# A change to a kernel

A Trainium2 kernel in Tile. Each change is traced through the code before it is run; then its result is given, and at the end why.

## The inputs

From the reference program:

~~~python
kernel_name = 'mk_adaln_d2_jaxref_r8_5f5e69'
~~~

The reference program's inputs, by name, type and shape:

~~~text
L0_attn_X: float32 [32, 256, 128]
L0_attn_W_q: float32 [128, 128]
L0_attn_W_k: float32 [128, 128]
L0_attn_W_v: float32 [128, 128]
L0_attn_b_q: float32 [128]
L0_attn_b_k: float32 [128]
L0_attn_b_v: float32 [128]
L0_ffn_w_gate: float32 [352, 128]
L0_ffn_w_up: float32 [352, 128]
L0_ffn_w_down: float32 [128, 352]
L0_c: float32 [32, 128]
L0_wmod: float32 [128, 768]
L1_attn_qkv_kernel: float32 [128, 384]
L1_attn_qkv_bias: float32 [1, 384]
L1_ffn_gate_w: float32 [8, 128]
L1_ffn_w1: float32 [8, 128, 704]
L1_ffn_w2: float32 [8, 704, 128]
L1_ffn_w3: float32 [8, 128, 704]
L1_c: float32 [32, 128]
L1_wmod: float32 [128, 768]
~~~

## The kernel

This version passes the check below. Parts that the changes do not touch are left out, as marked.

~~~python
import math
from collections import deque
from contextlib import ExitStack
import concourse.bass as bass
import concourse.tile as tile
from concourse import mybir
from concourse.masks import make_identity
from concourse._compat import with_exitstack
F32 = mybir.dt.float32
BF16 = mybir.dt.bfloat16
I32 = mybir.dt.int32
U32 = mybir.dt.uint32
# ... lines 13 to 15 left out
PSUM = bass.MemoryType.PSUM
P = 128
D = 128
TPG = 4
GT = TPG * P
# ... lines 21 to 27 left out
def adaln_two_layers(ctx: ExitStack, tc: tile.TileContext, ins, out: bass.AP):
    nc = tc.nc
    X = ins["L0_attn_X"].flatten_outer_dims()
    NTOK = X.shape[0]
    NG = NTOK // GT
    NB = ins["L0_c"].shape[0]
# ... lines 34 to 41 left out
    NP = len(PAIRS)
    ST, HALF = 256, 128
# ... lines 44 to 47 left out
    TOKEN, WEIGHT, RES, GATE, ROW = D, D + 1, D + 3, 2 * D + 3, 3 * D + 3
    NONE = 1 << 20
    HEADS, G, C = 16, 16, 8
    HPT = P // HEADS
    NPOS = HEADS * G
    SCALE0 = 1.0 / math.sqrt(D)
    SCALE1 = 1.0 / math.sqrt(2.0 * D)
    const = ctx.enter_context(tc.tile_pool(name="const", bufs=1))
    xpool = ctx.enter_context(tc.tile_pool(name="xres", bufs=1))
    ln = ctx.enter_context(tc.tile_pool(name="ln", bufs=3))
    dram = ctx.enter_context(tc.tile_pool(name="dram", bufs=1, space=bass.MemoryType.DRAM))
# ... lines 59 to 66 left out
    mps = mod_in.enter_context(tc.tile_pool(name="modps", bufs=2, space=PSUM))
# ... lines 68 to 75 left out
    c_sb = [mod_load(f"c{l}", ins[f"L{l}_c"], [NB, D]) for l in range(2)]
    wmod_sb = [mod_load(f"wmod{l}", ins[f"L{l}_wmod"], [D, 6 * D]) for l in range(2)]
    xg = []
    for g in range(NG):
        xg.append(xpool.tile([P, TPG, D], F32, tag=f"x{g}", name=f"x{g}"))
    def load_x(g):
        nc.sync.dma_start(xg[g], X[g * GT : (g + 1) * GT, :].rearrange("(i p) d -> p i d", p=P))
# ... lines 83 to 86 left out
    bq = raw_load("bq", ins["L0_attn_b_q"].unsqueeze(1), [D, 1])
    bk = raw_load("bk", ins["L0_attn_b_k"].unsqueeze(1), [D, 1])
# ... lines 89 to 92 left out
    for which in ("gate", "up"):
# ... lines 94 to 99 left out
    for g in range(3, NG):
# ... lines 101 to 103 left out
    slots = dram.tile([ROWS, ROW], F32, name="slots")
    ident = const.tile([P, P], F32, tag="ident", name="ident")
    make_identity(nc, ident)
# ... lines 107 to 109 left out
    for l in range(2):
        sc = mp.tile([NB, D], F32, tag=f"sc{l}", name=f"sc{l}")
        nc.scalar.activation(sc, c_sb[l], AF.Silu)
        pt = mps.tile([P, 512], F32, tag="mps", name=f"mps_t{l}")
        nc.tensor.transpose(pt[:, :NB], sc, ident[:NB, :NB])
        scT = mp.tile([D, NB], F32, tag=f"scT{l}", name=f"scT{l}")
        nc.vector.tensor_copy(scT, pt[:, :NB])
        pm = mps.tile([P, 512], F32, tag="mps", name=f"mps_m{l}")
        for k in range(6):
            nc.tensor.matmul(
                pm[:, k * NB : (k + 1) * NB],
# ... lines 121 to 125 left out
        m = const.tile([D, 6, NB], F32, tag=f"mod{l}", name=f"mod{l}")
        nc.vector.tensor_copy(m.rearrange("p k b -> p (k b)"), pm[:, : 6 * NB])
        for k in (1, 4):
            nc.vector.tensor_scalar_add(m[:, k, :], m[:, k, :], 1.0)
        for k in (2, 5):
            mag = mp.tile([D, NB], F32, tag=f"mag{l}{k}", name=f"mag{l}{k}")
            nc.scalar.activation(mag, m[:, k, :], AF.Abs)
            nc.vector.tensor_scalar_max(mag, mag, 0.25)
            sgn = mp.tile([D, NB], F32, tag=f"sgn{l}{k}", name=f"sgn{l}{k}")
            nc.vector.tensor_scalar(sgn, m[:, k, :], 0.0, 2.0, ALU.is_ge, ALU.mult)
            nc.vector.scalar_tensor_tensor(m[:, k, :], sgn, -1.0, mag, ALU.add, ALU.mult)
        modT.append(m)
    mod_in.close()
    def moments(g, tag):
        x = xg[g]
        st = ln.tile([P, TPG, 6], F32, tag="st", name=f"st{tag}{g}")
        mv = ln.tile([P, TPG, 2], F32, tag="mv", name=f"mv{tag}{g}")
        for i in range(TPG):
# ... lines 144 to 149 stand in the diff
        nmean = ln.tile([P, TPG], F32, tag=f"nmean{tag}", name=f"nmean{tag}{g}")
        nc.gpsimd.tensor_tensor(nmean, mv[:, :, 0], rstd, ALU.mult)
        nc.gpsimd.tensor_scalar(nmean, nmean, -1.0, None, ALU.mult)
        return nmean, rstd
    def scaled(g, tag, nmean, rstd):
        x = xg[g]
        xn = ln.tile([P, TPG, D], F32, tag="xn", name=f"xn{tag}{g}")
        for i in range(TPG):
            nc.scalar.activation(
                xn[:, i, :], x[:, i, :], AF.Identity, bias=nmean[:, i : i + 1], scale=rstd[:, i : i + 1]
            )
        return xn
    def transposed(ps, src):
        for i in range(TPG):
            nc.tensor.transpose(ps[:, i * P : (i + 1) * P], src(i), ident)
    def modulated(dst, ps, mod, k, g):
        for h in range(2):
            b = 2 * g + h
            nc.scalar.activation(
                dst[:, h * 256 : (h + 1) * 256],
                ps[:, h * 256 : (h + 1) * 256],
                AF.Identity,
                bias=mod[:, k, b : b + 1],
                scale=mod[:, k + 1, b : b + 1],
            )
    def gated(dst, src, mod, k, g):
        for h in range(2):
            b = 2 * g + h
            nc.scalar.activation(
                dst[:, h * 256 : (h + 1) * 256],
                src[:, h * 256 : (h + 1) * 256],
                AF.Copy,
                scale=mod[:, k, b : b + 1],
            )
    def spread(ps, col):
        nc.tensor.transpose(ps, col.to_broadcast([D, P]), ident)
    with ExitStack() as ph:
        wsb = ph.enter_context(tc.tile_pool(name="b_w", bufs=1))
        empty = wsb.tile([P, ROW], F32, tag="empty", name="empty")
        nc.gpsimd.memset(empty, 0.0)
        nc.gpsimd.memset(empty[:, TOKEN : TOKEN + 1].bitcast(I32), NONE)
        for n in range(NP):
            nc.sync.dma_start(
                slots[n * NTOK : n * NTOK + ST, :].rearrange("(p n) c -> p n c", p=P),
                empty.unsqueeze(1).to_broadcast([P, ST // P, ROW]),
            )
        one = ph.enter_context(tc.tile_pool(name="ab_one", bufs=1))
        sb2 = ph.enter_context(tc.tile_pool(name="ab_sb2", bufs=2))
        sb3 = ph.enter_context(tc.tile_pool(name="ab_sb3", bufs=3))
        sb4 = ph.enter_context(tc.tile_pool(name="ab_sb4", bufs=4))
        ps = ph.enter_context(tc.tile_pool(name="ab_ps", bufs=3, space=PSUM))
        ps_s = ph.enter_context(tc.tile_pool(name="a_ps_s", bufs=2, space=PSUM))
        ps_h = ph.enter_context(tc.tile_pool(name="b_ps_h", bufs=1, space=PSUM))
        ps_g = ph.enter_context(tc.tile_pool(name="b_ps_g", bufs=1, space=PSUM))
        ps_u = ph.enter_context(tc.tile_pool(name="b_ps_u", bufs=1, space=PSUM))
# ... lines 205 to 207 left out
        def stats(tag, g):
            kept["stats" + tag, g] = moments(g, tag)
        def norm(tag, g):
            kept["xn" + tag, g] = scaled(g, tag, *kept.pop(("stats" + tag, g)))
        def turn(tag, g, k):
            xn = kept.pop(("xn" + tag, g))
            pt = ps.tile([P, 512], F32, tag="ps", name=f"{tag}_xt{g}")
            transposed(pt, lambda i: xn[:, i, :])
            hT = sb2.tile([D, GT], F32, tag=f"hT{tag}", name=f"{tag}_hT{g}")
            modulated(hT, pt, modT[0], k, g)
            kept["hT" + tag, g] = hT
        def residual(tag, g):
            po = kept.pop(("po" + tag, g))
            xf = xg[g].rearrange("p i d -> p (i d)")
# ... lines 222 to 224 left out
            po = ps.tile([P, 512], F32, tag="ps", name=f"{tag}_po{g}")
            transposed(po, lambda i: oT[:, i * P : (i + 1) * P])
            kept["po" + tag, g] = po
        def a_qk(g):
            hT = kept.pop(("hTa", g))
            pq = ps.tile([P, 512], F32, tag="ps", name=f"a_pq{g}")
# ... lines 231 to 233 left out
            pk = ps.tile([P, 512], F32, tag="ps", name=f"a_pk{g}")
# ... lines 235 to 238 left out
        def a_v(g):
            hT = kept["hTa", g]
            pv = ps.tile([P, TPG, D], F32, tag="ps", name=f"a_pv{g}")
# ... lines 242 to 273 left out
        def a_ratio(g, h):
            p, sm = kept["p", g, h]
            rs = sb4.tile([P, 2], F32, tag="rs", name=f"a_rs{g}_{h}")
            nc.vector.reciprocal(rs, sm)
            kept["p", g, h] = p, rs
        def a_probs(g, h):
            p, rs = kept["p", g, h]
            nc.gpsimd.tensor_tensor(p, p, rs.unsqueeze(2).to_broadcast([P, 2, 256]), ALU.mult)
        def a_turn_probs(g, h):
            p, _ = kept.pop(("p", g, h))
            pt = ps.tile([P, 2, 256], F32, tag="ps", name=f"a_pt{g}_{h}")
# ... lines 285 to 293 left out
            av = ps.tile([P, 512], F32, tag="ps", name=f"a_av{g}")
# ... lines 295 to 308 left out
        def fp4_rounding(pool, src, sc, n, p, tag, name):
            F = FP4_BLOCK
# ... lines 311 to 313 left out
            xn = pool.tile([p, n, F], F32, tag=f"xn{tag}", name=f"qx{name}")
# ... lines 315 to 330 left out
        wT = {which: wsb.tile([D, HID0], F32, tag=f"w{which}T", name=f"w{which}T") for which in ("gate", "up")}
# ... lines 332 to 350 left out
                    pw = ps.tile([P, 512], F32, tag="ps", name=f"b_pwd{ci}")
# ... lines 352 to 354 left out
            pw = ps.tile([P, 512], F32, tag="ps", name=f"b_pw{which}")
# ... lines 356 to 360 left out
        def b_tokens(g):
            hT = kept.pop(("hTb", g))
# ... lines 363 to 375 left out
        def b_turn(g):
            hq = kept.pop(("hq", g))
            pt = ps.tile([P, 512], F32, tag="ps", name=f"b_qt{g}")
            transposed(pt, lambda i: hq[:, i, :])
            hT = sb2.tile([D, GT], F32, tag="hqT", name=f"b_hqT{g}")
# ... lines 381 to 383 left out
        def b_gate(g, i):
            hT = kept["hqT", g]
            pg = ps_g.tile([P, 512], F32, tag="g", name=f"b_pg{g}_{i}")
            nc.tensor.matmul(pg[:, :HID0], lhsT=hT[:, i * P : (i + 1) * P], rhs=wT["gate"], start=True, stop=True)
# ... lines 388 to 390 left out
        def b_up(g, i):
            hT = kept["hqT", g]
            pu = ps_u.tile([P, 512], F32, tag="u", name=f"b_pu{g}_{i}")
            nc.tensor.matmul(pu[:, :HID0], lhsT=hT[:, i * P : (i + 1) * P], rhs=wT["up"], start=True, stop=True)
            kept["pu", g, i] = pu
        def b_product(g, i):
            nc.vector.tensor_tensor(
                kept["hh", g][:, i, :], kept.pop(("sl", g, i)), kept.pop(("pu", g, i))[:, :HID0], ALU.mult
            )
        def b_scale_h(g):
            kept.pop(("hqT", g))
            kept["sch", g] = fp4_scale(sb2, by_block(kept["hh", g]), NH, P, "h", f"h{g}")
        def b_round_h(g, k):
            if k == 0:
                hh, sc = kept.pop(("hh", g)), kept.pop(("sch", g))
                kept["rh", g] = fp4_rounding(one, by_block(hh), sc, NH, P, "h", f"h{g}")
            made = next(kept["rh", g])
            if k == 2:
                kept["rh", g] = made
        def b_restore_h(g):
            hq2 = sb2.tile([P, TPG, HID0], F32, tag="hq2", name=f"b_hq2{g}")
            fp4_restored(by_block(hq2), *kept.pop(("rh", g)), NH, P)
            kept["hq2", g] = hq2
        def b_turn_h(g, ci):
            c0, cn = HCH[ci]
            if ci == 0:
                kept["hq2T", g] = one.tile([P, len(HCH), GT], F32, tag="hq2T", name=f"b_hq2T{g}")
            hq2 = kept["hq2", g]
            pt = ps.tile([P, 512], F32, tag="ps", name=f"b_pt{g}_{ci}")
            transposed(pt[:cn, :], lambda i: hq2[:, i, c0 : c0 + cn])
            nc.scalar.copy(kept["hq2T", g][:cn, ci, :], pt[:cn, :])
        def b_down(g):
            kept.pop(("hq2", g))
            hq2T = kept.pop(("hq2T", g))
            py = ps.tile([P, 512], F32, tag="ps", name=f"b_py{g}")
# ... lines 426 to 430 left out
            oT = one.tile([D, GT], F32, tag="oTb", name=f"b_oT{g}")
            gated(oT, py, modT[0], 5, g)
            kept["oTb", g] = oT
        period = [
            (4, a_scores, 0), (4, a_scores, 1), (4, a_max, 0), (4, a_max, 1), (4, a_exp, 0), (4, a_exp, 1),
            (3, back, "a"), (3, residual, "a"), (3, stats, "b"), (5, a_v), (5, a_v_bias), (5, a_qk), (1, b_turn),
            (4, a_ratio, 0), (4, a_ratio, 1), (4, a_probs, 0), (4, a_probs, 1), (2, b_round_x), (2, b_restore_x),
            (1, b_gate, 0), (1, b_up, 0), (-1, b_turn_h, 0), (-1, b_turn_h, 1), (6, stats, "a"), (3, norm, "b"),
# ... lines 439 to 444 left out
        def take(step, lead, of, *more):
            g = step + lead
            if 0 <= g < NG:
                if of in (stats, norm, turn, residual, back):
                    of(more[0], g, *more[1:])
                else:
                    of(g, *more)
        with tc.manual_schedule(
            engines={mybir.EngineType.PE, mybir.EngineType.DVE, mybir.EngineType.Activation, mybir.EngineType.Pool}
        ):
            for t in range(-6, NG + 1):
                for lead, *piece in period:
                    take(t, lead, *piece)
                for of, ahead in ((turn_weights, 4), (quantise_weights, 5)):
                    if 0 <= t + ahead < 3:
                        of(("gate", "up", "down")[t + ahead])
    raw_in.close()
    dw = ctx.enter_context(tc.tile_pool(name="r_one", bufs=1))
    r_sb2 = ctx.enter_context(tc.tile_pool(name="r_sb2", bufs=2))
    r_rows = ctx.enter_context(tc.tile_pool(name="r_rows", bufs=5))
    r_ps = ctx.enter_context(tc.tile_pool(name="r_ps", bufs=1, space=PSUM))
    with ExitStack() as ph:
# ... lines 467 to 472 stand in the diff
        ps_o = ph.enter_context(tc.tile_pool(name="c_ps_o", bufs=1, space=PSUM))
        wr = dw.tile([NEXP, D], F32, tag="wr", name="wr")
        nc.sync.dma_start(wr, ins["L1_ffn_gate_w"])
        pw = ps.tile([P, 512], F32, tag="ps", name="d_pwr")
        nc.tensor.transpose(pw[:, :NEXP], wr, ident[:NEXP, :NEXP])
        wrT = dw.tile([D, NEXP], F32, tag="wrT", name="wrT")
        nc.vector.tensor_copy(wrT, pw[:, :NEXP])
        E = ACTIVE
        BATCHES = [list(range(b, min(b + 3, NG - 1))) for b in range(0, NG - 1, 3)] + [[NG - 1]]
        EARLY = BATCHES[-3][-1]
        NT = max(map(len, BATCHES)) * TPG
        later = dw.tile([P, NT, E], F32, tag="later", name="later")
        for e in range(E):
            nc.gpsimd.memset(later[:, :, e : e + 1], float(E - 1 - e))
        nxt = dw.tile([P, NP], F32, tag="nxt", name="nxt")
        for n in range(NP):
            nc.gpsimd.memset(nxt[:, n : n + 1], float(n * NTOK))
        before_f = dw.tile([P, P], F32, tag="before_f", name="before_f")
        nc.gpsimd.memset(before_f, 1.0)
        nc.gpsimd.affine_select(
            out=before_f, in_=before_f, compare_op=ALU.is_gt, fill=0.0, base=0,
            pattern=[[1, P]], channel_multiplier=-1,
# ... lines 495 to 499 left out
        gates = {}
        for k in (2, 5):
            gates[k] = dram.tile([NB, D], F32, name=f"gates{k}")
            pw = ps.tile([P, 512], F32, tag="ps", name=f"d_pgate{k}")
            nc.tensor.transpose(pw[:NB, :D], modT[1][:, k, :], ident)
            gateT = dw.tile([NB, D], F32, tag=f"gateT{k}", name=f"gateT{k}")
            nc.vector.tensor_copy(gateT, pw[:NB, :D])
            nc.sync.dma_start(gates[k][:, :], gateT)
        ones_b = dw.tile([P, P], BF16, tag="ones_b", name="ones_b")
        nc.gpsimd.memset(ones_b, 1.0)
        L = 32
        HR = L // 2
        B = 64
        NQ = NPOS // B
        NB2 = TPG // 2
        NU = NB2 * 2 * 2
        NBK = NB2 * 2 * NQ
        SEEN = [[(3, 0, 4 * B), (0, 4 * B, B)], [(2, 0, 3 * B), (1, 3 * B, 2 * B)]]
        SEES = [[(0, B, 4 * B), (3, 0, B)], [(1, 0, 3 * B), (2, 3 * B, 2 * B)]]
        W = 5 * B
        assert L * B == 2 * 2 * 2 * NPOS and P == 2 * B == 4 * L
        identb = one.tile([P, P], BF16, tag="identb", name="identb")
        nc.vector.tensor_copy(identb, ident)
        def column(name, pattern):
            row = one.tile([P, P], F32, tag="row", name=f"row_{name}")
            dims = {f"d{n}": k for n, (_, k) in enumerate(pattern)}
            nc.gpsimd.iota(
                row.rearrange("p (" + " ".join(dims) + ") -> p " + " ".join(dims), **dims), pattern=pattern, base=0,
                channel_multiplier=0, allow_small_or_imprecise_dtypes=True,
            )
            pw = ps.tile([P, 512], F32, tag="ps", name=f"c_col_{name}")
            nc.tensor.transpose(pw[:, :P], row, ident)
            col = one.tile([P, 1], F32, tag=f"col_{name}", name=f"col_{name}")
            nc.vector.tensor_copy(col, pw[:, 0:1])
            return col
        posq = column("pos", [[0, 2], [1, B]])
        which_h = column("h", [[0, 4], [1, 2], [0, HR]])
        half = one.tile([P, 2], F32, tag="half", name="half")
        nc.vector.tensor_copy(half[:, 1:2], which_h)
        nc.vector.tensor_scalar(half[:, 0:1], which_h, -1.0, 1.0, ALU.mult, ALU.add)
        posk = one.tile([P, B], F32, tag="posk", name="posk")
        nc.gpsimd.iota(posk, pattern=[[1, B]], base=0, channel_multiplier=0, allow_small_or_imprecise_dtypes=True)
        mask_q = one.tile([P, 2, B], BF16, tag="mask_q", name="mask_q")
        for j in range(2):
            nc.vector.tensor_scalar(mask_q[:, j, :], posk, posq, MASKED, ALU.is_gt, ALU.mult)
        toks = []
        for i in range(2):
            t = one.tile([P, 3, G, L], F32, tag=f"tok{i}", name=f"tok{i}")
            nc.gpsimd.memset(t, 0.0)
            for col in (C, HR + C):
                nc.gpsimd.memset(t[:, 1:3, :, col : col + 1], 1.0)
# ... lines 551 to 561 stand in the diff
            transposed(pt, lambda i: m["xn"][:, i, :])
            m["hT"] = one.tile([D, GT], F32, tag="hT", name=f"c_hT{g}")
            modulated(m["hT"], pt, modT[1], 0, g)
        def c_qkv(g, i):
            m = made[g]
            j, h = divmod(i, 2)
            pq = ps.tile([P, 512], F32, tag="ps", name=f"c_pq{g}_{i}")
            nc.tensor.matmul(
                pq[:, : 3 * D], lhsT=m["hT"][:, i * P : (i + 1) * P], rhs=wqkv, start=True, stop=True
            )
            nc.vector.tensor_tensor(
                toks[j].rearrange("p t g c -> p g t c")[:, :, :, h * HR : h * HR + C], split(pq[:, : 3 * D]), split(bqkv), ALU.add
            )
        def c_rows(g, j, t):
            m = made[g]
            if t == 0:
                if j == 0:
                    m["q"] = sb3.tile([P, NB2, 2 * NPOS], F32, tag="q", name=f"c_q{g}")
# ... lines 580 to 587 stand in the diff
            for h in range(2):
                nc.scalar.activation(
                    qx[:, :, h, :], m["q"][:, j, :].rearrange("p (b n) -> p b n", n=B), AF.Copy, scale=half[:, h : h + 1]
                )
        def c_apart_k(g, j):
            m = made[g]
            kx = m["kx", j] = sb5.tile([P, 2 * NPOS, 2], F32, tag="kx", name=f"c_kx{g}_{j}")
            for h in range(2):
# ... lines 596 to 611 stand in the diff
                nc.tensor.transpose(pt[:, b, :], vx[:, at : at + P], ident)
            nc.scalar.copy(m["vT", j][:, NQ * e : NQ * (e + 1), :, :].rearrange("p j l c -> p j (l c)"), pt)
        def maxima(u):
            g, n = u
            j, e, sub = n // 4, n // 2 % 2, n % 2
            qx, k = made[g]["qx", j], made[g]["k", j]
            if n == 0:
                outs["mx", g] = sb2.tile([P, NU, 4, 5], F32, tag="mx", name=f"c_mx{g}")
            mx = outs["mx", g]
            s = [ps_s.tile([P, 2, 512], F32, tag="s", name=f"c_s{g}_{n}_{x}") for x in range(2)]
            for x, (b, at, w) in enumerate(SEEN[sub]):
                for lane in range(4):
                    rows = slice(lane * L, (lane + 1) * L)
                    nc.tensor.matmul(
                        s[lane // 2][:, lane % 2, at : at + w],
                        lhsT=qx[rows, NQ * e + b, :, :].rearrange("p h n -> p (h n)"),
                        rhs=k[rows, e * NPOS : e * NPOS + w], start=(x == 0), stop=False,
                    )
            for lane in range(4):
                to = s[lane // 2][:, lane % 2, 0:W].rearrange("p (b n) -> p b n", n=B)
                nc.tensor.matmul(
                    to[:, 3:5, :] if sub == 0 else to[:, 2:5:2, :], lhsT=identb, rhs=mask_q, start=False, stop=True,
                )
            for x in range(2):
                nc.vector.tensor_reduce(
                    mx[:, n, 2 * x : 2 * x + 2, :],
                    s[x][:, :, 0:W].rearrange("p l (b n) -> p l b n", n=B),
                    AX.X, ALU.max, negate=True,
                )
        def gather_maxima(g):
            mx = outs.pop(("mx", g)).rearrange("p (u s) l b -> p s u l b", s=2)
            m = sb2.tile([P, 4, NU // 2, NQ], F32, tag="m", name=f"c_m{g}")
            to = lambda b: m.rearrange("p l u b -> p b u l")[:, b, :, :]
            nc.vector.tensor_reduce(to(3), mx[:, 0, :, :, 0:4], AX.X, ALU.min)
            nc.vector.tensor_copy(to(0), mx[:, 0, :, :, 4])
            nc.vector.tensor_reduce(to(2), mx[:, 1, :, :, 0:3], AX.X, ALU.min)
            nc.vector.tensor_tensor(to(1), mx[:, 1, :, :, 3], mx[:, 1, :, :, 4], ALU.min)
# ... lines 649 to 657 stand in the diff
                for h in range(2):
                    row = lane * L + h * HR + C
                    nc.sync.dma_start(
                        q[row : row + 1, :, :], mT[lane * NBK : (lane + 1) * NBK, h * B : (h + 1) * B]
                    )
        def probs(u):
            g, n = u
            j, e, sub = n // 4, n // 2 % 2, n % 2
            q, kx = made[g]["q"][:, j, :], made[g]["kx", j].rearrange("p n h -> p (n h)")
            s = [ps_s.tile([P, 2, 512], F32, tag="s", name=f"c_t{g}_{n}_{x}") for x in range(2)]
            for x, (b, at, w) in enumerate(SEES[sub]):
                for lane in range(4):
                    rows = slice(lane * L, (lane + 1) * L)
                    nc.tensor.matmul(
                        s[lane // 2][:, lane % 2, at : at + w],
                        lhsT=kx[rows, (NQ * e + b) * P : (NQ * e + b + 1) * P],
                        rhs=q[rows, (e + 1) * NPOS - w : (e + 1) * NPOS], start=(x == 0), stop=(x == 1),
                    )
            p = []
            for x in range(2):
                t = sb5.tile([P, 2, 6 * B], F32, tag="p", name=f"c_p{g}_{n}_{x}")
                nc.scalar.activation(t[:, :, 0:W], s[x][:, :, 0:W], AF.Exp, scale=SCALE1)
                diagonal = t.rearrange("p l (b n) -> p (l b) n", n=B)[:, 0::3, :] if sub else t[:, :, 0 : 2 * B]
                nc.gpsimd.affine_select(
                    out=diagonal, in_=diagonal, compare_op=ALU.is_ge, fill=0.0, base=1,
                    pattern=[[0, 4], [2, B]] if sub else [[0, 2], [0, 2], [2, B]], channel_multiplier=-1,
# ... lines 684 to 686 left out
        def values(u, p):
            g, n = u
            j, e, sub = n // 4, n // 2 % 2, n % 2
            v = made[g]["vT", j]
            if n % 4 == 0:
                outs["po"] = ps_o.tile([P, 512], F32, tag="po", name=f"c_po{g}_{j}")
            po = outs["po"]
            for x, (b, at, w) in enumerate(SEES[sub]):
                for lane in range(4):
                    rows = slice(lane * L, (lane + 1) * L)
                    nc.tensor.matmul(
                        po[rows, (e + 1) * NPOS - w : (e + 1) * NPOS], lhsT=v[:, NQ * e + b, lane, :],
                        rhs=p[lane // 2][:, lane % 2, at : at + w], start=(sub == 0 and x == 0), stop=(sub == 1 and x == 1),
                    )
            if n % 4 == 3:
                if j == 0:
                    outs["o", g] = r_sb2.tile([P, NB2, G, L], F32, tag="o", name=f"c_o{g}")
                nc.vector.transpose(outs["o", g][:, j, :, :], po.rearrange("p (r g) -> p g r", g=G))
        def c_ratio(g):
            made.pop(g)
            o = outs.pop(("o", g)).rearrange("p j g (h c) -> p j g h c", h=2)
            rs = r_sb2.tile([P, NB2, G, 2], F32, tag="rs", name=f"c_rs{g}")
            nc.vector.reciprocal(
# ... lines 710 to 726 stand in the diff
            )
        def c_add(g):
            nc.gpsimd.tensor_tensor(xg[g], xg[g], outs.pop(("a", g))[0], ALU.add)
        toward, batch_of = {}, {}
# ... lines 731 to 751 stand in the diff
            transposed(pt, lambda i: m["xn"][:, i, :])
            m["hT"] = dw.tile([D, GT], F32, tag="hT", name=f"d_hT{g}")
            modulated(m["hT"], pt, modT[1], 3, g)
        def d_logits(g):
            m = toward[g]
            n = batch_of[g].index(g)
            if n == 0:
                outs["lg"] = r_sb2.tile([P, NT, E], F32, tag="lg", name=f"d_lg{g}")
            pl = r_ps.tile([P, TPG, E], F32, tag="ps", name=f"d_pl{g}")
            for i in range(TPG):
                nc.tensor.matmul(
                    pl[:, i, :], lhsT=m["hT"][:, i * P : (i + 1) * P], rhs=wrT[:, :E], start=True, stop=True
                )
            m["lg"] = outs["lg"]
            nc.scalar.copy(outs["lg"][:, n * TPG : (n + 1) * TPG, :], pl)
        def d_back(g):
            m = toward[g]
            pt = r_ps.tile([P, TPG, D], F32, tag="ps", name=f"d_ht{g}")
            for i in range(TPG):
                nc.tensor.transpose(pt[:, i, :], m["hT"][:, i * P : (i + 1) * P], ident)
            nc.scalar.copy(m["rows"][:, :, 0:D], pt)
# ... lines 773 to 775 left out
        def d_probs(g):
            m = toward[g]
            nt = len(batch_of[g]) * TPG
            m["per"] = per = lambda a: a.to_broadcast([P, nt, E])
# ... lines 780 to 785 left out
        def d_rank(g):
            m = toward[g]
# ... lines 788 to 790 left out
            nc.vector.tensor_tensor(pr, pr, m["per"](z), ALU.mult)
# ... lines 792 to 798 left out
        def d_choose(g):
            m = toward[g]
            sel, cw, tot = small(g, "sel", E), small(g, "cw", E), small(g, "tot", 1)
            nc.vector.tensor_scalar(sel, m["rank"], 1.5, None, ALU.is_lt)
            nc.vector.tensor_tensor(cw, sel, m["pr"], ALU.mult)
            nc.vector.tensor_reduce(tot, cw, AX.X, ALU.add)
            nc.vector.reciprocal(tot, tot)
            nc.vector.tensor_tensor(cw, cw, m["per"](tot), ALU.mult)
            m["sel"], m["cw"] = sel, cw
        def d_pair(g):
            m = toward[g]
# ... lines 810 to 812 left out
            for e in range(E - 1):
                k = E - 1 - e
                to = slice(n, n + k)
                first = lambda a: a[:, :, e : e + 1].to_broadcast([P, nt, k])
                nc.vector.tensor_tensor(pair[:, :, to], sel[:, :, e + 1 :], first(sel), ALU.mult)
                nc.vector.tensor_tensor(wa[:, :, to], pair[:, :, to], first(cw), ALU.mult)
                nc.vector.tensor_tensor(wb[:, :, to], pair[:, :, to], cw[:, :, e + 1 :], ALU.mult)
# ... lines 820 to 823 left out
        def d_count(g):
# ... lines 825 to 833 left out
            pn = r_ps.tile([P, NT + 1, NP], F32, tag="ps", name=f"d_pn{g}")
# ... lines 835 to 843 left out
            at = m["at"] = r_sb2.tile([P, NT + 1, NP], F32, tag="at", name=f"d_at{g}")
# ... lines 845 to 848 left out
        def d_place(g):
# ... lines 850 to 859 left out
        def d_scatter(g, k):
# ... lines 861 to 863 left out
            else:
                n, i = divmod(k, TPG)
                put = nc.gpsimd.indirect_dma_start(
# ... lines 867 to 882 left out
        def row_const(name, shape, values):
            t = consts[name] = dw.tile(shape, F32, tag=f"t_{name}", name=f"t_{name}")
            flat = t.rearrange("o a b -> o (a b)")
            for n, x in enumerate(values):
# ... lines 887 to 890 left out
        NMOST = max(n for n, _ in KINDS)
        number = dw.tile([1, NMOST], F32, tag="t_number", name="t_number")
        nc.gpsimd.iota(
            number, pattern=[[1, NMOST]], base=0, channel_multiplier=0, allow_small_or_imprecise_dtypes=True
# ... lines 895 to 901 left out
        def tables(kind):
            nt, width = KINDS[kind]
            t = lambda n, shape, ty=F32: (one if kind else dw).tile([1] + shape, ty, tag=f"t_{n}{kind}", name=f"t_{n}{kind}")
            full, whole = t("full", [NP]), t("whole", [NP], I32)
            nc.vector.scalar_tensor_tensor(
                full, nxt[0:1, :], float(width - 1) if kind == 2 else 0.0, region, ALU.add, ALU.subtract
            )
            nc.vector.tensor_copy(whole, full)
            nc.vector.tensor_scalar(whole, whole, width.bit_length() - 1, None, ALU.arith_shift_right)
            nc.vector.tensor_copy(full, whole)
            if kind > 0:
                nc.vector.scalar_tensor_tensor(full, done, float(-(ST // width)), full, ALU.mult, ALU.add)
            tri, begin = t("tri", [NP, NP]), t("begin", [NP])
            nc.vector.tensor_tensor(tri, earlier, full.unsqueeze(1).to_broadcast([1, NP, NP]), ALU.mult)
            nc.vector.tensor_reduce(begin, tri, AX.X, ALU.add)
            off, last = t("off", [NP]), t("last", [NP])
            nc.vector.scalar_tensor_tensor(off, begin, float(-width), region, ALU.mult, ALU.add)
            if kind > 0:
                nc.vector.scalar_tensor_tensor(off, done, float(ST), off, ALU.mult, ALU.add)
            nc.vector.scalar_tensor_tensor(last, nxt[0:1, :], float(-width), region, ALU.add, ALU.max)
            nc.vector.tensor_tensor(coef[:, 0, :], off[:, 1:], off[:, : NP - 1], ALU.subtract)
            nc.vector.tensor_tensor(coef[:, 3, :], last[:, 1:], last[:, : NP - 1], ALU.subtract)
            past, part, to = t("past", [nt, NP - 1]), t("part", [nt, 4, NP - 1]), t("to", [nt, 4])
            nc.vector.tensor_tensor(
                past, number[:, :nt].unsqueeze(2).to_broadcast([1, nt, NP - 1]),
                begin[:, 1:].unsqueeze(1).to_broadcast([1, nt, NP - 1]), ALU.is_ge,
            )
            nc.vector.tensor_tensor(
                part, past.unsqueeze(2).to_broadcast([1, nt, 4, NP - 1]),
                coef.unsqueeze(1).to_broadcast([1, nt, 4, NP - 1]), ALU.mult,
            )
            nc.vector.tensor_reduce(to, part, AX.X, ALU.add)
            nc.vector.tensor_scalar(to[:, :, 0], to[:, :, 0], off[:, 0:1], None, ALU.add)
            nc.vector.scalar_tensor_tensor(to[:, :, 0], number[:, :nt], float(width), to[:, :, 0], ALU.mult, ALU.add)
            nc.vector.tensor_scalar(to[:, :, 3], to[:, :, 3], last[:, 0:1], None, ALU.add)
            nc.vector.tensor_tensor(to[:, :, 0], to[:, :, 0], to[:, :, 3], ALU.min)
            nc.vector.tensor_scalar(to[:, :, 2], to[:, :, 2], 1.0, None, ALU.add)
            told[kind] = t("told", [nt, 4], I32)
            nc.vector.tensor_copy(told[kind], to)
            if kind < 2:
                more = t("more", [NP])
                nc.vector.tensor_scalar(more, begin, -1.0, float(nt), ALU.mult, ALU.add)
                nc.vector.tensor_scalar(more, more, 0.0, None, ALU.max)
                nc.vector.tensor_tensor(more, more, full, ALU.min)
                nc.vector.tensor_tensor(done, done, more, ALU.add)
        LAG = NU + 2
        BEHIND = 2
# ... lines 949 to 986 stand in the diff
                if 0 <= g < NG:
                    piece(g, *more)
        with tc.manual_schedule(
            engines={mybir.EngineType.PE, mybir.EngineType.DVE, mybir.EngineType.Activation, mybir.EngineType.Pool}
        ):
            for n in range(-2 * NU, 0):
                pieces(n, 0)
                pieces(n, 1)
            units = [(g, n) for g in range(NG) for n in range(NU)]
            ready = deque()
# ... lines 997 to 1010 stand in the diff
            for n in range(len(units) + LAG + BEHIND, (NG + 5) * NU + 4):
                for k in range(2):
                    for lead, piece, more in beside[n % NU][k]:
                        g = n // NU + lead
                        if 0 <= g < NG and piece(g, *more) is not False:
                            yield
    with ExitStack() as ph:
        one = ph.enter_context(tc.tile_pool(name="d_one", bufs=1))
        sb2 = ph.enter_context(tc.tile_pool(name="d_sb2", bufs=2))
        sb3 = ph.enter_context(tc.tile_pool(name="d_sb3", bufs=3))
        sb4 = ph.enter_context(tc.tile_pool(name="d_sb4", bufs=4))
        ps = ph.enter_context(tc.tile_pool(name="d_ps", bufs=1, space=PSUM))
        ps_g = ph.enter_context(tc.tile_pool(name="d_ps_g", bufs=2, space=PSUM))
        ps_u = ph.enter_context(tc.tile_pool(name="d_ps_u", bufs=2, space=PSUM))
        ps_y = ph.enter_context(tc.tile_pool(name="d_ps_y", bufs=1, space=PSUM))
        parts = []
        for c in range(NCH):
# ... lines 1028 to 1036 left out
        never = "made on the chip from counts of tokens, within these bounds for any counts"
# ... lines 1038 to 1046 left out
        def load(n):
            st = width(n)
            r = value(n, 0, ROWS - st)
            sl = sb4.tile([P, ST // P, ROW], F32, tag="slot", name=f"d_slot{n}")[:, : st // P, :]
            get = nc.sync.dma_start(sl, slots[bass.ds(r, st), :].rearrange("(b p) c -> p b c", p=P))
            if n < FIRST:
                tc.add_manual_dep(
                    get.ins, outs["last early"].ins.name,
                    mybir.DependencyInfo(mybir.DependencyClass.Sync, mybir.DependencyReason.DATA),
                    reason="rows of the early groups",
# ... lines 1057 to 1081 left out
        def turn(n):
            sl, st = loaded[n][0], width(n)
            pt = ps.tile([P, ST], F32, tag="ps", name=f"d_st{n}")[:, :st]
            for b in range(st // P):
                nc.tensor.transpose(pt[:, b * P : (b + 1) * P], sl[:, b, 0:D], ident)
            hT = sb2.tile([D, ST], F32, tag="sT", name=f"d_sT{n}")[:, :st]
            nc.vector.tensor_copy(hT, pt)
            turned[n] = hT
        def tile_of(n):
            sl, wg, wu, wd = loaded.pop(n)
            hT = turned.pop(n)
            st = width(n)
# ... lines 1094 to 1178 left out
~~~

## The check

Each version is built for the chip and then run in the instruction-level simulator with its race detector on. The run must end, and the outputs must be finite and agree with the reference within bounds. A version can fail by a data race, a semaphore race, a deadlock, NaN or inf, wrong values, a read of memory that it has not written, or a refusal by the build. The simulator fills memory that was never written with NaN and refuses most reads of bytes that still belong to an earlier tile. Tile gives a tile its slot at its first write; tiles of one tag take their slots in the order in which the code first writes them, while other ready work may be reordered; a deadlock over slots is found when the kernel is built.

## Change 1, to the kernel above

~~~diff
--- before.py
+++ after.py
@@ -144,6 +144,8 @@
             nc.vector.bn_stats(st[:, i, :], x[:, i, :])
         for i in range(TPG):
             nc.vector.bn_aggr(mv[:, i, :], st[:, i, :])
+        return scales(mv, g, tag)
+    def scales(mv, g, tag):
         rstd = ln.tile([P, TPG], F32, tag=f"rstd{tag}", name=f"rstd{tag}{g}")
         nc.gpsimd.tensor_scalar(rstd, mv[:, :, 1], LN_EPS, None, ALU.add)
         nc.gpsimd.tensor_tensor(rstd, rstd, mhalf, ALU.pow)
@@ -467,6 +469,7 @@
         one = ph.enter_context(tc.tile_pool(name="c_one", bufs=1))
         sb2 = ph.enter_context(tc.tile_pool(name="c_sb2", bufs=2))
         sb3 = ph.enter_context(tc.tile_pool(name="c_sb3", bufs=3))
+        sb4 = ph.enter_context(tc.tile_pool(name="c_sb4", bufs=4))
         sb5 = ph.enter_context(tc.tile_pool(name="c_sb5", bufs=5))
         ps = r_ps
         ps_s = ph.enter_context(tc.tile_pool(name="c_ps_s", bufs=3, space=PSUM))
@@ -551,11 +554,29 @@
             toks.append(t)
         made, outs = {}, {}
         split = lambda a: a.rearrange("p (g t c) -> p g t c", g=G, t=3)
-        def c_start(g):
-            made[g] = {"stats": moments(g, "c")}
-        def c_norm(g):
-            m = made[g]
-            m["xn"] = scaled(g, "c", *m["stats"])
+        def moments_half(m, g, tag, h):
+            x = xg[g]
+            if h == 0:
+                m["mv"] = ln.tile([P, TPG, 2], F32, tag=f"mv{tag}", name=f"mv{tag}{g}")
+            st = ln.tile([P, 2, 6], F32, tag=f"st{tag}", name=f"st{tag}{g}_{h}")
+            for i in range(2):
+                nc.vector.bn_stats(st[:, i, :], x[:, 2 * h + i, :])
+            for i in range(2):
+                nc.vector.bn_aggr(m["mv"][:, 2 * h + i, :], st[:, i, :])
+            if h == 1:
+                m["stats"] = scales(m.pop("mv"), g, tag)
+        def scaled_half(m, g, tag, h):
+            nmean, rstd = m["stats"]
+            if h == 0:
+                m["xn"] = ln.tile([P, TPG, D], F32, tag="xn", name=f"xn{tag}{g}")
+            for i in range(2 * h, 2 * h + 2):
+                nc.scalar.activation(
+                    m["xn"][:, i, :], xg[g][:, i, :], AF.Identity, bias=nmean[:, i : i + 1], scale=rstd[:, i : i + 1]
+                )
+        def c_start(g, h):
+            moments_half(made.setdefault(g, {}), g, "c", h)
+        def c_norm(g, h):
+            scaled_half(made[g], g, "c", h)
         def c_turn(g):
             m = made[g]
             pt = ps.tile([P, 512], F32, tag="ps", name=f"c_xt{g}")
@@ -580,8 +601,7 @@
                 to = m["q"][:, j, :]
             else:
                 to = m["kv"[t - 1], j] = sb2.tile([P, 2 * NPOS], F32, tag="kv"[t - 1], name=f"c_{'kv'[t - 1]}{g}_{j}")
-            to = to.rearrange("p (g r) -> p g r", g=G) if t == 2 else to.rearrange("p (r g) -> p g r", g=G)
-            nc.vector.transpose(to, toks[j][:, t, :, :])
+            nc.vector.transpose(to.rearrange("p (r g) -> p g r", g=G), toks[j][:, t, :, :])
         def c_apart_q(g, j):
             m = made[g]
             qx = m["qx", j] = sb2.tile([P, 2 * NQ, 2, B], F32, tag="qx", name=f"c_qx{g}_{j}")
@@ -596,16 +616,14 @@
                 nc.gpsimd.tensor_scalar(kx[:, :, h], m["k", j], half[:, h : h + 1], None, ALU.mult)
         def c_apart_v(g, j):
             m = made[g]
-            vx = m["vx", j] = sb2.tile([P, 2 * HR, G, 2], F32, tag="vx", name=f"c_vx{g}_{j}")
+            vx = m["vx", j] = sb2.tile([P, 2 * NPOS, 2], F32, tag="vx", name=f"c_vx{g}_{j}")
             for h in range(2):
-                nc.scalar.activation(
-                    vx[:, :, :, h], m["v", j].rearrange("p (g r) -> p r g", g=G), AF.Copy, scale=half[:, h : h + 1]
-                )
+                nc.scalar.activation(vx[:, :, h], m["v", j], AF.Copy, scale=half[:, h : h + 1])
         def c_v(g, j, e):
             m = made[g]
             if e == 0:
-                m["vT", j] = sb5.tile([P, 2 * NQ, 4, L], F32, tag="vT", name=f"c_vT{g}_{j}")
-            vx = m["vx", j].rearrange("p r g h -> p (r g h)")
+                m["vT", j] = sb4.tile([P, 2 * NQ, 4, L], F32, tag="vT", name=f"c_vT{g}_{j}")
+            vx = m["vx", j].rearrange("p n h -> p (n h)")
             pt = ps.tile([P, NQ, P], F32, tag="ps", name=f"c_pv{g}_{j}_{e}")
             for b in range(NQ):
                 at = (NQ * e + b) * P
@@ -649,9 +667,11 @@
             outs["m", g] = m
         def spread_maxima(g):
             m = outs.pop(("m", g))
+            pt = outs["pm", g] = ps.tile([P, 512], F32, tag="ps", name=f"c_pm{g}")
+            nc.tensor.transpose(pt[: 4 * NBK, :P], m.rearrange("p l u b -> p (l u b)"), ident)
+        def place_maxima(g):
+            pt = outs.pop(("pm", g))
             q = made[g]["q"].rearrange("p j (b n) -> p (j b) n", n=B)
-            pt = ps.tile([P, 512], F32, tag="ps", name=f"c_pm{g}")
-            nc.tensor.transpose(pt[: 4 * NBK, :P], m.rearrange("p l u b -> p (l u b)"), ident)
             mT = sb2.tile([4 * NBK, P], F32, tag="mT", name=f"c_mT{g}")
             nc.vector.tensor_copy(mT, pt[: 4 * NBK, :P])
             for lane in range(4):
@@ -710,17 +730,20 @@
                 rs.rearrange("p j g h -> p (j g) h"), o.rearrange("p j g h c -> p (j g) h c")[:, :, :, C]
             )
             a = dw.tile([P, TPG, D], F32, tag="a", name=f"c_a{g}")
-            for h in range(2):
-                nc.vector.tensor_tensor(
-                    a.rearrange("p (j h) (g c) -> p h j g c", h=2, c=C)[:, h, :, :, :], o[:, :, :, h, 0:C],
-                    rs[:, :, :, h : h + 1].to_broadcast([P, NB2, G, C]), ALU.mult,
-                )
             gate = dw.tile([P, 2, D], F32, tag="gate", name=f"c_gate{g}")
             for h in range(2):
                 nc.sync.dma_start(gate[:, h, :], gates[2][2 * g + h : 2 * g + h + 1, :].to_broadcast([P, D]))
-            outs["a", g] = a, gate
+            outs["a", g] = a, gate, o, rs
+            c_share(g, 0)
+        def c_share(g, h):
+            a, _, o, rs = outs["a", g]
+            nc.vector.tensor_tensor(
+                a.rearrange("p (j h) (g c) -> p h j g c", h=2, c=C)[:, h, :, :, :], o[:, :, :, h, 0:C],
+                rs[:, :, :, h : h + 1].to_broadcast([P, NB2, G, C]), ALU.mult,
+            )
         def c_gate(g):
-            a, gate = outs["a", g]
+            c_share(g, 1)
+            a, gate, *_ = outs["a", g]
             per_batch = a.rearrange("p (b i) d -> p b i d", b=2)
             nc.vector.tensor_tensor(
                 per_batch, per_batch, gate.unsqueeze(2).to_broadcast([P, 2, TPG // 2, D]), ALU.mult
@@ -731,21 +754,24 @@
         for groups in BATCHES:
             for g in groups:
                 batch_of[g] = groups
-        def d_start(g):
-            toward[g] = {"stats": moments(g, "d")}
-            rows = toward[g]["rows"] = r_rows.tile([P, TPG, ROW], F32, tag="rows", name=f"d_rows{g}")
-            nc.gpsimd.iota(
-                rows[:, :, TOKEN : TOKEN + 1].bitcast(I32), pattern=[[P, TPG], [0, 1]], base=g * GT,
-                channel_multiplier=1,
-            )
-            nc.gpsimd.tensor_copy(rows[:, :, RES : RES + D], xg[g])
-            for h in range(2):
-                nc.sync.dma_start(
-                    rows[:, 2 * h : 2 * h + 2, GATE : GATE + D],
-                    gates[5][2 * g + h : 2 * g + h + 1, :].unsqueeze(1).to_broadcast([P, 2, D]),
-                )
-        def d_norm(g):
-            toward[g]["xn"] = scaled(g, "d", *toward[g]["stats"])
+        def d_start(g, h):
+            m = toward.setdefault(g, {})
+            moments_half(m, g, "d", h)
+            if h == 0:
+                rows = m["rows"] = r_rows.tile([P, TPG, ROW], F32, tag="rows", name=f"d_rows{g}")
+                nc.gpsimd.iota(
+                    rows[:, :, TOKEN : TOKEN + 1].bitcast(I32), pattern=[[P, TPG], [0, 1]], base=g * GT,
+                    channel_multiplier=1,
+                )
+                for h in range(2):
+                    nc.sync.dma_start(
+                        rows[:, 2 * h : 2 * h + 2, GATE : GATE + D],
+                        gates[5][2 * g + h : 2 * g + h + 1, :].unsqueeze(1).to_broadcast([P, 2, D]),
+                    )
+        def d_keep(g):
+            nc.gpsimd.tensor_copy(toward[g]["rows"][:, :, RES : RES + D], xg[g])
+        def d_norm(g, h):
+            scaled_half(toward[g], g, "d", h)
         def d_turn(g):
             m = toward[g]
             pt = r_ps.tile([P, 512], F32, tag="ps", name=f"d_xt{g}")
@@ -949,38 +975,42 @@
         beside = [[[], []] for _ in range(NU)]
         def put(n, k, lead, piece, *more):
             beside[n][k].append((lead, piece, more))
-        put(0, 0, -1, gather_maxima)
-        put(0, 1, -1, spread_maxima)
-        put(1, 1, 2, c_start)
-        put(3, 1, 2, c_norm)
-        put(1, 0, 1, c_turn)
+        for h in range(2):
+            put(h, 0, 2, c_start, h)
+            put(5 + 2 * h, 1, 2, c_norm, h)
+        put(0, 0, 1, c_turn)
         for i in range(TPG):
-            put((2 + 2 * i) % NU, 0, 1 - (2 + 2 * i) // NU, c_qkv, i)
+            put((2 + 2 * i) % NU, 1, 1 - (2 + 2 * i) // NU, c_qkv, i)
         for j in range(NB2):
             for n, k, piece, more in (
-                (5, 1, c_rows, (0,)), (6, 1, c_rows, (1,)), (6, 1, c_apart_q, ()), (7, 0, c_rows, (2,)),
-                (7, 1, c_apart_k, ()), (7 + j, 1, c_apart_v, ()), (9, 1, c_v, (0,)), (12 - j, 1, c_v, (1,)),
+                (5, 0, c_rows, (0,)), (6, 1, c_apart_q, ()), (7, 0, c_rows, (1,)), (8, 1, c_apart_k, ()),
+                (10, 0, c_rows, (2,)), (12, 1, c_apart_v, ()), (13, 1, c_v, (0,)), (15, 1, c_v, (1,)),
             ):
                 n += 4 * j
                 put(n % NU, k, 1 - n // NU, piece, j, *more)
-        put(3, 1, -2, c_ratio)
-        put(4, 0, -2, c_gate)
-        put(4, 1, -2, c_add)
-        put(6, 1, -2, d_start)
-        put(0, 1, -3, d_norm)
-        put(2, 1, -3, d_turn)
-        put(4, 1, -3, d_logits)
-        put(5, 1, -3, d_back)
+        put(0, 0, -1, gather_maxima)
+        put(1, 0, -1, spread_maxima)
+        put(1, 0, -1, place_maxima)
+        put(4, 0, -2, c_ratio)
+        put(5, 0, -2, c_gate)
+        put(5, 1, -2, c_add)
+        for h in range(2):
+            put(6 + h, 0, -2, d_start, h)
+            put(1 + 2 * h, 1, -3, d_norm, h)
+        put(2, 1, -3, d_keep)
+        put(4, 0, -3, d_turn)
+        put(6, 0, -3, d_logits)
+        put(2, 0, -4, d_back)
         last_of = lambda piece: lambda g, *more: piece(g, *more) if g == batch_of[g][-1] else False
         for n, k, lead, piece in (
-            (4, 1, -3, d_probs), (5, 1, -3, d_rank), (6, 1, -3, d_choose), (7, 1, -3, d_pair),
-            (1, 0, -4, d_count), (2, 1, -4, d_place),
+            (1, 0, -4, d_probs), (2, 0, -4, d_rank), (3, 0, -4, d_choose), (4, 0, -4, d_pair),
+            (5, 0, -4, d_count), (6, 0, -4, d_place),
         ):
             put(n, k, lead, last_of(piece))
         for k in range(NT):
-            put((3 + k) % NU, 1, -4 - (3 + k) // NU, last_of(d_scatter), k)
-        put(5, 1, -4, lambda g: tables(0) if g == EARLY else tables(1) if g == NG - 1 else False)
-        put(6, 1, -4, lambda g: tables(2) if g == NG - 1 else False)
+            put((7 + k) % NU, 1, -4 - (7 + k) // NU, last_of(d_scatter), k)
+        put(6, 1, -4, lambda g: tables(0) if g == EARLY else tables(1) if g == NG - 1 else False)
+        put(7, 0, -4, lambda g: tables(2) if g == NG - 1 else False)
         def pieces(n, k):
             for lead, piece, more in beside[n % NU][k]:
                 g = n // NU + lead
@@ -997,14 +1027,11 @@
             for n in range(len(units) + LAG + BEHIND):
                 if n < len(units):
                     maxima(units[n])
-                early = n % 2 == 1 or n >= len(units) + LAG
-                if early and len(ready) >= min(BEHIND, len(units) + LAG + BEHIND - n):
+                if len(ready) >= min(BEHIND, len(units) + LAG + BEHIND - n):
                     values(*ready.popleft())
                 pieces(n, 0)
                 if LAG <= n < len(units) + LAG:
                     ready.append((units[n - LAG], probs(units[n - LAG])))
-                if not early and len(ready) > BEHIND:
-                    values(*ready.popleft())
                 pieces(n, 1)
             assert not ready
         def remaining():
~~~

### Trace

1. The diff, hunk by hunk.
 - `scales` is split out of `moments`; tags `rstd`, `nmean` as before.
 - A new SBUF pool `c_sb4`, bufs 4.
 - `moments_half` and `scaled_half`: per-half statistics, new `ln` tags `mvc`, `mvd`, `stc`, `std`; tag `xn` kept.
 - `c_rows`: `v` now has the `(r g)` layout, like q and k.
 - `c_apart_v`, `c_v`: `vx` becomes [P, 512, 2]; `vT` moves from 5 to 4 buffers.
 - `spread_maxima` is cut into itself and `place_maxima`; the PSUM tile goes through `outs["pm", g]`.
 - `c_ratio`, `c_gate`: the product is cut into `c_share(g, 0)` and `c_share(g, 1)`.
 - `d_start` in halves, new `d_keep`, `d_norm` in halves.
 - The `put` table is rewritten: new slots, leads and k.
 - The unit loop pops `values` at every step before `pieces(n, 0)`.

2. Constants. TPG = 4, so NB2 = 2 and NU = 8; NQ = 256/64 = 4; NBK = 16; LAG = 10; BEHIND = 2. A piece at offset n with lead λ runs for group g when the step divided by 8 is g - λ. Within a step the order is `maxima`, `values`, `pieces(n, 0)`, `probs`, `pieces(n, 1)`.

3. Do the statistics exist before use? `c_start(g, 0)` runs at 8(g-2) and makes `m["mv"]`; `c_start(g, 1)` at 8(g-2)+1 fills rows 2 and 3 and calls `scales`. `c_norm` follows at +5 and +7. Both halves of `xn` are written before `c_turn` at 8(g-1). The d halves: start at 8g+22 and 8g+23, norm at 8g+25 and 8g+27, turn at 8g+28. Every byte has a writer before its reader.

4. Does the new v layout agree with its reader? `c_apart_v` used to permute `(g r)` into `r g`; now the transpose writes `(r g)` straight away, and `vx[:, :, h]` in n order is r then g. `c_v` flattens to n then h, the same flat order as before. The destination `"p (r g) -> p g r"` is the form that q and k use. The contents are unchanged.

5. `values` timing. `probs` of unit 0 is appended at step 10, of unit 1 at step 11; step 12 begins with length 2 and pops unit 0. In general unit u pops at u + 12. At the end, step len+10 pops len-2 and step len+11 has threshold min(2, 1) = 1 and pops len-1; `assert not ready` holds. `values(g, 7)` runs at 8g+19 and `c_ratio` at 8g+20, so `made.pop(g)` comes after its last user.

6. `vT` with four buffers: first writes at 8g+5 and 8g+9, last reads at 8g+15 and 8g+19. The fifth tile is wanted at 8g+21, after the first is free at 8g+15. This closes. `kx`: writes at 8g and 8g+4, last reads by `probs` at 8g+13 and 8g+17; the sixth comes at 8g+20. `q`: made at 8g-3, last read at 8g+17, fourth at 8g+21.

7. `toks`. `c_qkv` i = 0..3 sits at offsets 2, 4, 6, 8, all k = 1. toks[0] is complete at 4 and read at 5, 7 and 10 (k = 0); the next group overwrites it at 10 (k = 1). toks[1] is complete at 8, read at 9, 11 and 14 (k = 0), overwritten at 14 (k = 1). Both are in order.

8. The PSUM tile across the split: `ps = r_ps`, bufs 1, tag `ps`. Could another `ps` tile be written between `spread_maxima` and `place_maxima`? They are put one after the other in `beside[1][0]`, so nothing lies between them. Closed.

9. The feature-major tile `hT` of the c part. Its line is `m["hT"] = one.tile([D, GT], F32, tag="hT", ...)`, with `one` = `c_one`, bufs 1: one slot for all groups. The writer is `modulated` on ScalarE in `c_turn`; the readers are four matmuls, `lhsT=m["hT"][:, i * P : (i + 1) * P]` in `c_qkv`.
 After the change, `put(0, 0, 1, c_turn)` places `c_turn(g)` at 8(g-1), k = 0. `c_qkv(g, 3)` has (2 + 6) % 8 = 0, lead 1 - 1 = 0, k = 1, so it runs at step 8g, k = 1. `c_turn(g+1)` is also at step 8g, but k = 0, which comes first.
 Before, `c_turn` was at slot 1 and `c_qkv(g, 3)` at slot 0, k = 0, so the last reader came first.

10. Could this just be a late wait that resolves? Take step 0. At step -8, `c_turn(0)` wrote hT(0); `c_qkv(0, 0..2)` ran at -6, -4, -2. At step 0, `pieces(0, 0)` emits `c_turn(1)`:
 - the four transposes write `pt` `c_xt1` into the only `ps` slot;
 - `modulated` reads `pt` and first writes hT(1), so it needs the `hT` slot, still held by hT(0), whose last accessor is `c_qkv(0, 3)`.
 Then `pieces(0, 1)` emits `c_qkv(0, 3)`: its matmul first writes `pq`, again `tag="ps"` of the same bufs-1 pool, so it needs `c_xt1` released. `c_xt1` is released only after `modulated` has read it.

11. Does anything break that circle? `modulated` waits for the matmul of `c_qkv(0, 3)` to give up hT(0); the matmul waits for `modulated` to give up `c_xt1`. Reordering PE alone does not help: tiles of one tag take slots in code order, and `c_xt1` precedes `pq`. PE and Activation are both under `manual_schedule` besides. No second `hT` or `ps` slot exists: `c_one` and `r_one` are separate pools, and `r_ps` has `bufs=1`. The condition is only NG ≥ 2, which `BATCHES[-3]` implies. The cycle is certain.

12. Remaining places. The d part's `hT` in `dw` is turned at 8g+28, read by `d_logits` at 8g+30 and `d_back` at 8g+34, and written next at 8g+36, so it is in order. `c_share(g, 1)` writes the second half of `a` before the gate product reads it. `d_keep` copies `xg` at 8g+26, after `c_add` at 8g+21. The bodies of `d_count`, `d_place` and part of `d_scatter` are left out; their order among themselves is kept.

13. Weighing. The value layout, the statistics halves and the `values` queue all close. The single-slot `hT` written for group 1 before group 0's last matmul, together with the single `ps` slot, forms a two-instruction cycle on every schedule, found over slots at the build. The forecast is a deadlock.

Verdict before the run: it deadlocks (chance of passing: 3 in 100).

### Result

The version deadlocked.

~~~text
DeadlockException: Deadlock detected!
Tile c_gate1_5568 (needed by I-5569, InstDMACopy from kernel.py::735) is waiting for a slot of tag 'gate' of pool 'r_one' (bufs=1); all of that tag's slots are held by c_gate0_5091.
Tile c_pq0_3_4272 (needed by I-4273, InstMatmult from kernel.py::590) is waiting for a slot of tag 'ps' of pool 'r_ps' (bufs=1); all of that tag's slots are held by c_xt1_4264.
Tile c_hT1_4269 (needed by I-4270, InstActivation from kernel.py::170) is waiting for a slot of tag 'hT' of pool 'c_one' (bufs=1); all of that tag's slots are held by c_hT0_4206.
If the tiles on a line above must be live at the same time, raise bufs= for their tag or give some of them another tag.
  line 1202, in kernel: with _tile.TileContext(nc) as tc:
~~~

## Trying a fix

Steps 9 to 11 found it: `c_pq0_3` waits for the `ps` slot of `c_xt1`, and `c_hT1` waits for the `hT` slot of `c_hT0`. The `gate` line, `c_gate1` behind `c_gate0`, only follows. `c_qkv(g, 3)` must come before `c_turn(g + 1)`; reordering the puts needs no extra buffer.

~~~diff
--- before.py
+++ after.py
@@ -979,7 +979,7 @@
             put(h, 0, 2, c_start, h)
             put(5 + 2 * h, 1, 2, c_norm, h)
-        put(0, 0, 1, c_turn)
         for i in range(TPG):
             put((2 + 2 * i) % NU, 1, 1 - (2 + 2 * i) // NU, c_qkv, i)
+        put(0, 1, 1, c_turn)
         for j in range(NB2):
             for n, k, piece, more in (
~~~

At step 8g the list for k = 1 now emits `c_qkv(g, 3)` and then `c_turn(g + 1)`, so `hT` is free before its next write and the `ps` tiles follow one another. `c_norm` ends at 8g-1 and the next `c_qkv` starts at 8g+2, so both neighbours keep their order. No space is added. The counts for `toks`, `kx`, `vT`, `p` and `rows` also close; what remains is a fault in the left-out routing bodies. Chance of passing: 88 in 100.

The patched version passed the check.

The run confirms that emitting `c_turn` after the last `c_qkv` of the group before removes the deadlock, and with it the `gate` line; the patched version was not run on a chip. The patch cures the fault. It gives up the early place of `c_turn` at k = 0, before `probs`; the rest of change 1 stays. Putting only `c_qkv(g, 3)` at k = 0 ahead of `c_turn` would likely serve too, untested. The count for `rows` in the try rests on the body of `d_scatter`, part of which is left out; the run of the patched version met no fault there.

## Why change 1 failed

With one slot, the next tile's first write waits for the previous tile's last use, and slots of a tag follow code order. The check states that a tile gets its slot at its first write and that the tiles of a tag are first written in code order; the message shows the waits for slots that are still held. Before change 1, `put(1, 0, 1, c_turn)` stood one offset after the last `c_qkv`, at offset 0, and that protected the single `hT` slot.

On a chip. The build stops while the instructions are being ordered, so no program exists and nothing reaches a chip.

The trace in hindsight. The forecast was right. Steps 9 to 11 decided it and hold: the offsets of `c_turn` and `c_qkv`, the single `hT` slot and the single `ps` slot. The trace did not foresee the `gate` line, which is gone in the patched version although nothing about `gate` was changed, so it was no second cause. Step 12 left the bodies of `d_count`, `d_place` and part of `d_scatter` open because their lines are left out; the patched version moves only the `put` of `c_turn`, so they raise no failure in the check.

To carry over. When a schedule table is reordered, check for every tag whether the first write that needs a slot again now precedes the last use of the tile that holds it; with one slot that is the next group's writer against the previous group's last reader. Where it does, check whether that last use itself waits, directly or through other waits or the order on an engine, for the writer, as here through the single `ps` slot that the writer's own input holds. Only then does the wait close into a deadlock.
